# A change to a kernel

A Trainium2 kernel in raw Bass. Each change is traced through the code before it is run; then its result is given, and at the end why.

## The inputs

From the reference program:

~~~python
kernel_name = 'mk_cond_resid_d4_seqx_r8_0c6b38'
~~~

The reference program's inputs, by name, type and shape:

~~~text
x: float32 [32, 32, 256]
itok_B_0_7: int32 [32]
fside_8xS_0: float32 [8, 32]
itok_B_1_198: int32 [32]
itok_Bx257_0_4111: int32 [32, 257]
itok_B_37_3939: int32 [32]
itok_B_0_6: int32 [32]
L0_cond_weights: float32 [8, 32, 32]
L1_cond_weights: float32 [200, 32, 32]
L2_cond_Wq: float32 [256, 256]
L2_cond_Wk: float32 [128, 256]
L2_cond_Wv: float32 [128, 256]
L2_cond_Wo: float32 [256, 256]
L2_cond_q_norm_scale: float32 [32]
L2_cond_k_norm_scale: float32 [32]
L2_cond_k_blocks: float32 [4112, 4, 16, 32]
L2_cond_v_blocks: float32 [4112, 4, 16, 32]
L3_cond_W: float32 [256, 256]
L3_cond_A: float32 [8, 16, 256]
L3_cond_Bm: float32 [8, 256, 16]
L3_cond_scalings: float32 [8]
~~~

## The kernel

This version passes the check below.

~~~python
import concourse.bass as bass
from concourse import mybir
from contextlib import ExitStack
import numpy as np
B, T, D = 32, 32, 256
TOK = B * T
NT = TOK // 128
BT = 128 // T
S0, S1 = 8, 200
H, G, HD = 8, 4, 32
BLK, WIN, NBLK = 16, 128, 257
NPOOL = 16 * NBLK
NSLOT = (WIN - 1 + T + BLK - 2) // BLK + 1
NKEY = NSLOT * BLK
HK = NKEY // 2
BR = 128 // NSLOT
RT = (B + BR - 1) // BR
RP = [min(BR, B - j * BR) * NSLOT for j in range(RT)]
NR = B * NSLOT
NA, RANK = 8, 16
SCALE = 256.0 ** -0.5
EPS = 1e-6
BIG = float(2.0 ** 100)
MAGIC = 1.5 * 2.0 ** 23
TWO_PI_HI = 6.28125
TWO_PI_LO = float(2 * np.pi - 6.28125)
PI_SAFE = 3.1415925
COLS_A = [("batch_in_tile", BT), ("channel", 1), ("read_batch", RT * B), ("slot", RT), ("read_row", RT),
          ("write_batch", B), ("half", 1), ("write_row", 1), ("offset", 8), ("code", 1), ("adapter", 1),
          ("index", 1), ("group_parity", 2), ("inv_freq", 16), ("half_sign", 32), ("subject", 2), ("same_channel", 32), ("other_parity", 2)]
COLS_B = [("ident", 128), ("iota", 128), ("later", 128), ("distance", NKEY), ("same_token", 128)]
def columns(table):
    at, out = 0, {}
    for name, n in table:
        out[name] = (at, at + n)
        at += n
    return out, at
AT_A, WA = columns(COLS_A)
AT_B, WB = columns(COLS_B)
def constants():
    p = np.arange(128)
    v = {}
    v["batch_in_tile"] = (p[:, None] // T == np.arange(BT)[None]).astype(np.float32)
    v["channel"] = (p % 32)[:, None]
    rb = np.arange(RT)[None] * BR + p[:, None] // NSLOT
    v["read_batch"] = (rb[:, :, None] == np.arange(B)[None, None]).reshape(128, -1)
    v["slot"] = np.repeat((p % NSLOT)[:, None], RT, 1)
    v["read_row"] = rb * NBLK
    wb = (p % 64) // 2
    v["write_batch"] = wb[:, None] == np.arange(B)[None]
    v["half"] = (p % 2)[:, None]
    v["write_row"] = (wb * NBLK)[:, None]
    v["offset"] = 2 * np.arange(8)[None] + (p // 64)[:, None]
    v["code"] = ((p // T) * 2 + (p % T) // 16)[:, None]
    v["adapter"] = (p // RANK)[:, None]
    v["index"] = p[:, None]
    v["group_parity"] = ((p // 32) % 2)[:, None] == np.arange(2)[None]
    inv = 1.0 / np.float32(10000.0) ** (np.arange(16, dtype=np.float32) / np.float32(16))
    v["inv_freq"] = np.repeat(inv[None].astype(np.float32), 128, 0)
    v["half_sign"] = np.repeat(np.where(np.arange(32) < 16, 1.0, -1.0)[None], 128, 0)
    v["subject"] = p[:, None] // 32 + 4 * np.arange(2)[None]
    v["same_channel"] = (p[:, None] % 32) == np.arange(32)[None]
    v["other_parity"] = np.where((p // 64)[:, None] == np.arange(2)[None], 0.0, -100000.0)
    v["ident"] = p[:, None] == p[None]
    v["iota"] = np.repeat(p[None], 128, 0)
    v["later"] = (p[None] > p[:, None]) & (p[None] // 64 == p[:, None] // 64)
    c = np.arange(NKEY)
    v["distance"] = (c % NSLOT * BLK + c // NSLOT)[None] - (p % T)[:, None]
    v["same_token"] = (p[:, None] % T) == (p[None] % T)
    a = np.concatenate([v[n].astype(np.float32) for n, _ in COLS_A], 1)
    b = np.concatenate([v[n].astype(np.float32) for n, _ in COLS_B], 1)
    return np.ascontiguousarray(a), np.ascontiguousarray(b)
def build(nc, x, index_rows, fside, table, w0, w1, wqkvT_in, woT_in, norm_scales, kblocks, vblocks, w3T_in,
          aT_in, bT_in, scaling_rows, const_a, const_b, out):
    f32, bf16, i32 = mybir.dt.float32, mybir.dt.bfloat16, mybir.dt.int32
    ALU, ACT, AX = mybir.AluOpType, mybir.ActivationFunctionType, mybir.AxisListType
    x_rows = x.rearrange("(n b) t d -> (b t) n d", b=BT)
    out_rows = out.rearrange("(n b) t d -> (b t) n d", b=BT)
    table_rows = table.rearrange("b (n o) -> (b n) o", o=1)
    w1_rows = w1.rearrange("s c d -> (s c) d")
    k_rows = kblocks.rearrange("n g o d -> n (g o d)")
    v_rows = vblocks.rearrange("n g o d -> n (g o d)")
    ctx = ExitStack()
    with ctx:
        def sb(name, shape, dt=f32):
            return ctx.enter_context(nc.sbuf_tensor(name, shape, dt))
        def sem(name):
            return ctx.enter_context(nc.semaphore(name))
        ca = sb("ca", [128, WA])
        cb = sb("cb", [128, WB])
        def A_(name):
            return ca[:, AT_A[name][0]:AT_A[name][1]]
        def B_(name):
            return cb[:, AT_B[name][0]:AT_B[name][1]]
        ident = B_("ident")
        spread = sb("spread", [128, BT, 128], bf16)
        vec_i = sb("vec_i", [128, 4, B], i32)
        vec = sb("vec", [128, 4, B])
        tokv = sb("tokv", [128, 4, NT])
        idx1f = sb("idx1f", [128, NT])
        idx1 = sb("idx1", [128, NT], i32)
        rkv = sb("rkv", [128, 4, RT])
        ridx = sb("ridx", [128, RT], i32)
        rblk_i = sb("rblk_i", [128, RT], i32)
        rblk = sb("rblk", [128, RT])
        wtmp = sb("wtmp", [128, B])
        wkv = sb("wkv", [128, 8])
        widx = sb("widx", [128, 2], i32)
        wtab_i = sb("wtab_i", [128, 2], i32)
        wtab = sb("wtab", [128, 4])
        wrap = sb("wrap", [128, 8])
        wblk = sb("wblk", [128, 8])
        wlive = sb("wlive", [128, 8])
        dead = sb("dead", [128, 8])
        hot = sb("hot", [S0, B])
        bias_all = sb("bias_all", [128, NT, BT])
        bias = sb("bias", [128, NT])
        tok = sb("tok", [128, 6, NT])
        pos = sb("pos", [128, 2 * NT])
        trig = sb("trig", [128, 2, 2 * NT, 16])
        nscale = sb("nscale", [128, 2, HD])
        nsign = sb("nsign", [128, 2, HD])
        rope_c = sb("rope_c", [128, 2 * NT, HD])
        rope_s = sb("rope_s", [128, 2 * NT, HD])
        dist = sb("dist", [128, 2, NKEY])
        maskb = sb("maskb", [128, NT, NKEY], bf16)
        fside_sb = sb("fside_sb", [S0, BT, HD])
        scal = sb("scal", [128, 1])
        amask = sb("amask", [128, B])
        w0_sb = sb("w0_sb", [128, 2, 32])
        subj = sb("subj", [128, 2, B])
        wg = sb("wg", [128, NT, 32])
        xs = sb("xs", [128, NT, D])
        kz = sb("kz", [128, RT, BLK * 128])
        early = kz[:, :, :].rearrange("p j n -> p (j n)")
        bd = early[:, 0:2048].rearrange("p (m n q) -> p m n q", m=2, n=NT)
        ang = early[:, 4608:4864].rearrange("p (n i) -> p n i", n=2 * NT)
        turn = early[:, 4864:5376].rearrange("p (k n i) -> p k n i", k=2, n=2 * NT)
        red = early[:, 5376:5888].rearrange("p (k n i) -> p k n i", k=2, n=2 * NT)
        wqkvT = sb("wqkvT", [128, 2, 512])
        w3T = sb("w3T", [128, 2, D])
        abT = sb("abT", [128, 512])
        sq_a = sb("sq_a", [128, NT // 2, 384])
        ra = sb("ra", [128, 2, 12, HD])
        rb = sb("rb", [128, 2, 12, HD])
        ss = sb("ss", [128, 3, NT, 12])
        eps = sb("eps", [128, 1])
        ones_b = sb("ones_b", [128, 1], bf16)
        wlive16 = sb("wlive16", [128, BLK])
        qr = sb("qr", [128, NT, D])
        new = sb("new", [128, 8, 2, 128])
        kraw = sb("kraw", [128, RT, BLK * 128])
        vraw = sb("vraw", [128, RT, BLK * 128])
        keep = sb("keep", [128, RT, BLK])
        OH = sb("OH", [128, BLK, NR])
        KT = sb("KT", [128, B, NKEY])
        VT = sb("VT", [128, B, NKEY])
        kt = KT[:, :, :].rearrange("p b c -> p (b c)")
        xT = kt[:, 0:2048].rearrange("p (c t) -> p c t", c=2)
        xTo = kt[:, 2048:4096].rearrange("p (c o b i) -> p c o b i", c=2, o=BLK, b=B)
        perm = kt[:, 4096:5120].rearrange("p (n q) -> p n q", n=NT)
        sq_b = kt[:, 4096:4096 + NT // 2 * 384].rearrange("p (n q) -> p n q", n=NT // 2)
        def squares(n, count):
            return (sq_a, sq_b)[n // (NT // 2)][:, n % (NT // 2):n % (NT // 2) + count, :]
        vflat = VT[:, :, :].rearrange("p b c -> p (b c)")
        wrow = vflat[:, 1024:2048]
        eq = vflat[:, 2048:3072]
        ohb = OH[:, :, :].rearrange("p o r -> p (o r)").bitcast(bf16).rearrange("p (o r k) -> p o r k", o=BLK, k=2)
        rrow = vflat[:, 3456:3456 + NR]
        rtmp = eq[:, 0:RT * B].rearrange("p (j b) -> p j b", j=RT)
        pick4 = eq[:, 512:640].rearrange("p (v n b) -> p v n b", v=4, b=BT)
        pick0 = vflat[:, 3584:5632].rearrange("p (k n) -> p k n", k=2)
        vz, kzc = kz, vraw
        NQB = 4
        QB = early[:, 0:NQB * 1024].rearrange("p (k b g q) -> p k b g q", k=NQB, b=BT, g=2)
        kflat = kraw[:, :, :].rearrange("p j n -> p (j n)")
        def carve(at, n):
            return kflat[:, at:at + n], at + n
        P_, at = carve(0, 3 * 2 * NKEY)
        P = P_.rearrange("p (k g c) -> p k g c", k=3, g=2)
        PT_, at = carve(at, 2 * 512)
        PT = PT_.rearrange("p (k n) -> p k n", k=2)
        V2_, at = carve(at, 4 * 256)
        V2 = V2_.rearrange("p (k n) -> p k n", k=4)
        QT_, at = carve(at, B * 2 * T)
        QT = QT_.rearrange("p (b q) -> p b q", b=B)
        woT_, at = carve(at, 2 * D)
        woT = woT_.rearrange("p (h o) -> p h o", h=2)
        x3T_, at = carve(at, 256)
        x3T = x3T_.rearrange("p (c t) -> p c t", c=2)
        xam, at = carve(at, 128)
        oT = sb("oT", [128, 2, 128])
        nmax = sb("nmax", [128, B, 2])
        rsum = sb("rsum", [128, B, 2])
        rinv = sb("rinv", [128, B, 2])
        bank = [ctx.enter_context(nc.psum_tensor(f"bank{i}", [128, 512], f32)) for i in range(8)]
        s_vec = sem("s_vec")
        s_ca = sem("s_ca")
        s_cb = sem("s_cb")
        s_x = [sem("s_x0"), sem("s_x1")]
        s_w0 = sem("s_w0")
        s_small = sem("s_small")
        s_wqkv = sem("s_wqkv")
        s_w3 = sem("s_w3")
        s_g1 = sem("s_g1")
        s_rt = sem("s_rt")
        s_wt = sem("s_wt")
        s_k = sem("s_k")
        s_v = sem("s_v")
        s_out = sem("s_out")
        v_idx1 = sem("v_idx1")
        v_pick0 = sem("v_pick0")
        v_idxt = sem("v_idxt")
        v_ridx = sem("v_ridx")
        v_hot = sem("v_hot")
        v_perm = sem("v_perm")
        v_bd = sem("v_bd")
        v_angles = sem("v_angles")
        v_mask = sem("v_mask")
        v_blk = sem("v_blk")
        v_oh = sem("v_oh")
        v_keep = sem("v_keep")
        v_x1 = sem("v_x1")
        v_x2 = sem("v_x2")
        v_zread = sem("v_zread")
        v_sums = sem("v_sums")
        v_mid = sem("v_mid")
        v_dist = sem("v_dist")
        v_rope = sem("v_rope")
        v_max = sem("v_max")
        v_v2 = sem("v_v2")
        v_norm = sem("v_norm")
        v_x3 = sem("v_x3")
        v_xam = sem("v_xam")
        v_fin = sem("v_fin")
        v_chain = sem("v_chain")
        g_ones = sem("g_ones")
        v_live = sem("v_live")
        a_oh = sem("a_oh")
        p_hit = sem("p_hit")
        s_wo = sem("s_wo")
        g_zk = sem("g_zk")
        g_zv = sem("g_zv")
        g_qb = sem("g_qb")
        a_ot = sem("a_ot")
        a_x3t = sem("a_x3t")
        a_same = sem("a_same")
        a_trig = sem("a_trig")
        a_wrow = sem("a_wrow")
        a_xt = sem("a_xt")
        a_sq = sem("a_sq")
        a_root = sem("a_root")
        a_z = sem("a_z")
        a_dist = sem("a_dist")
        a_qt = sem("a_qt")
        a_t1 = sem("a_t1")
        a_exp = sem("a_exp")
        a_pt = sem("a_pt")
        p_pick = sem("p_pick")
        p_bias = sem("p_bias")
        p_l0 = sem("p_l0")
        p_l1 = sem("p_l1")
        p_xt = sem("p_xt")
        p_idx = sem("p_idx")
        p_z = sem("p_z")
        p_qt = sem("p_qt")
        p_t1 = sem("p_t1")
        p_s = sem("p_s")
        p_v2 = sem("p_v2")
        p_pt = sem("p_pt")
        p_o = sem("p_o")
        p_y = sem("p_y")
        p_x3t = sem("p_x3t")
        p_xa = sem("p_xa")
        p_h = sem("p_h")
        PICK_BANK = [0, 1]
        L0_BANK = [3, 4]
        L1_BANK = [5, 6]
        XT_BANK = [7, 2]
        Z_BANK = [4, 5, 6]
        QT_BANK = [0, 1]
        T1_BANK = [2, 3, 7, 4, 5, 6]
        S_BANK = [0, 1, 2]
        PT_BANK = [3, 4]
        V2_BANK, O_BANK, TAIL_BANK = 5, 6, 7
        NT1 = 2 * BLK
        HITS = {0: range(0, 4), 1: range(4, 8), 2: range(8, 12), 3: range(12, 16)}
        def t1_dst(k):
            return (VT if k < BLK else KT)[:, :, NSLOT * (k % BLK):NSLOT * (k % BLK) + NSLOT]
        def t1_src(k):
            return bank[T1_BANK[k % 6]][:, 0:NR].rearrange("p (b s) -> p b s", b=B)
        OH_DVE = 12
        def clear_args(dst, raw, j):
            r = RP[j]
            return (dst[0:r, j, :].rearrange("p (o g d) -> p g o d", g=G, o=BLK),
                    raw[0:r, j, :].rearrange("p (g o d) -> p g o d", g=G, o=BLK),
                    keep[0:r, j, :].unsqueeze(1).unsqueeze(3).broadcast_to([r, G, BLK, HD]))
        block = ctx.enter_context(nc.Block())
        @block.sync
        def _(sp):
            sp.dma_start(vec_i[:, :, :], index_rows.partition_broadcast(128)).then_inc(s_vec, 16)
            sp.dma_start(ca[:, :], const_a).then_inc(s_ca, 16)
            sp.dma_start(w0_sb[:, :, :], w0.rearrange("(k s) c d -> (s c) k d", k=2)).then_inc(s_w0, 16)
            sp.dma_start(fside_sb[:, :, :], fside.rearrange("s (a d) -> s a d", a=1).broadcast_to([S0, BT, HD]))\
                .then_inc(s_w0, 16)
            sp.dma_start(xs[:, 0:4, :], x_rows[:, 0:4, :]).then_inc(s_x[0], 16)
            sp.dma_start(xs[:, 4:8, :], x_rows[:, 4:8, :]).then_inc(s_x[1], 16)
            sp.dma_start(cb[:, :], const_b).then_inc(s_cb, 16)
            sp.dma_start(wqkvT[:, :, :], wqkvT_in).then_inc(s_wqkv, 16)
            sp.dma_start(nscale[:, :, :], norm_scales.partition_broadcast(128)).then_inc(s_small, 16)
            sp.dma_start(scal[:, :], scaling_rows).then_inc(s_small, 16)
            sp.dma_start(w3T[:, :, :], w3T_in).then_inc(s_w3, 16)
            sp.dma_start(abT[:, 0:256].rearrange("p (c n) -> p c n", c=2), aT_in).then_inc(s_w3, 16)
            sp.dma_start(abT[:, 256:512], bT_in).then_inc(s_w3, 16)
            sp.wait_ge(g_zk, RT)
            sp.dma_start(woT[:, :, :], woT_in).then_inc(s_wo, 16)
            for n in range(NT):
                sp.wait_ge(v_fin, n + 1)
                sp.dma_start(out_rows[:, n, :], xs[:, n, :]).then_inc(s_out, 16)
            sp.wait_ge(s_out, 16 * NT)
        @block.gpsimd
        def _(pool):
            pool.memset(eps[:, :], HD * EPS).then_inc(g_ones, 1)
            pool.memset(ones_b[:, :], 1.0).then_inc(g_ones, 1)
            def gather(dst, src, idx, done):
                pool.indirect_dma_start(out=dst, out_offset=None, in_=src,
                                        in_offset=bass.IndirectOffsetOnAxis(ap=idx, axis=0)).then_inc(done, 16)
            pool.wait_ge(v_idx1, 1)
            for n in range(NT):
                gather(wg[:, n, :], w1_rows, idx1[:, n:n + 1], s_g1)
            pool.wait_ge(v_idxt, 1)
            for j in range(RT):
                gather(rblk_i[0:RP[j], j:j + 1], table_rows, ridx[0:RP[j], j:j + 1], s_rt)
            for j in range(2):
                gather(wtab_i[:, j:j + 1], table_rows, widx[:, j:j + 1], s_wt)
            pool.wait_ge(s_rt, 16 * RT)
            for j in range(RT):
                gather(kraw[0:RP[j], j, :], k_rows, rblk_i[0:RP[j], j:j + 1], s_k)
            for j in range(RT):
                gather(vraw[0:RP[j], j, :], v_rows, rblk_i[0:RP[j], j:j + 1], s_v)
            pool.wait_ge(v_keep, 1)
            pool.wait_ge(a_trig, 1)
            for raw, dst, landed, done in ((vraw, vz, s_v, g_zv), (kraw, kzc, s_k, g_zk)):
                pool.wait_ge(landed, 16 * RT)
                if dst is kzc:
                    pool.wait_ge(g_zv, RT)
                for j in range(RT):
                    pool.tensor_tensor(*clear_args(dst, raw, j), ALU.mult).then_inc(done, 1)
            pool.wait_ge(p_t1, BLK)
            pool.wait_ge(a_qt, NT)
            for n in range(NT):
                if n >= NQB:
                    pool.wait_ge(p_s, BT * (n - NQB + 1))
                for g in range(G):
                    src = QT[:, BT * n:BT * n + BT, :]
                    pool.tensor_tensor(QB[:, n % NQB, :, g // 2, 64 * (g % 2):64 * (g % 2) + 64], src,
                                       A_("batch_in_tile")[:, g:g + 1].unsqueeze(2).broadcast_to([128, BT, 2 * T]),
                                       ALU.mult).then_inc(g_qb, 1)
        @block.scalar
        def _(act):
            act.wait_ge(s_ca, 16)
            act.wait_ge(s_cb, 16)
            for b in range(BT):
                nc.scalar.activation(spread[:, b, :], B_("same_token"), ACT.Copy,
                                     scale=A_("batch_in_tile")[:, b:b + 1]).then_inc(a_same, 1)
            act.wait_ge(p_idx, 1)
            for h in range(2):
                nc.scalar.activation(wrow[:, 512 * h:512 * h + 512], bank[h][:, :], ACT.Copy).then_inc(a_wrow, 1)
            nc.scalar.activation(rrow, bank[3][:, 0:NR], ACT.Copy).then_inc(a_wrow, 1)
            for n in range(NT):
                act.wait_ge(p_xt, n + 1)
                nc.scalar.activation(xT[:, :, 128 * n:128 * n + 128],
                                     bank[XT_BANK[n % 2]][:, 0:256].rearrange("p (c t) -> p c t", c=2),
                                     ACT.Copy).then_inc(a_xt, 1)
                nc.scalar.activation(xTo[:, :, :, BT * n:BT * n + BT, :].rearrange("p c o b i -> p c o (b i)"),
                                     bank[XT_BANK[n % 2]][:, 256:512].rearrange("p (c o e) -> p c o e", c=2, o=BLK),
                                     ACT.Copy).then_inc(a_xt, 1)
            act.wait_ge(v_angles, 1)
            nc.scalar.activation(trig[:, :, :, :], red[:, :, :, :], ACT.Sin).then_inc(a_trig, 1)
            act.wait_ge(v_live, 1)
            for o in range(OH_DVE, BLK):
                nc.scalar.activation(OH[:, o, :], rrow, ACT.Square, bias=wlive16[:, o:o + 1], scale=-1.0)\
                    .then_inc(a_oh, 1)
            for o in range(OH_DVE, BLK):
                act.wait_ge(a_oh, o - OH_DVE + 1)
                nc.scalar.activation(OH[:, o, :], OH[:, o, :], ACT.Relu, bias=1.0, scale=-1.0).then_inc(a_oh, 1)
            def queries_out(n):
                act.wait_ge(p_qt, n + 1)
                src = bank[QT_BANK[n % 2]][:, 0:256].rearrange("p (h b t) -> p b h t", h=2, b=BT)
                dst = QT[:, BT * n:BT * n + BT, :].rearrange("p b (h t) -> p b h t", h=2)
                nc.scalar.activation(dst, src, ACT.Copy).then_inc(a_qt, 1)
            def root(m):
                act.wait_ge(v_sums, m + 1)
                nc.scalar.activation(ss[:, 1, 2 * m:2 * m + 2, :], ss[:, 0, 2 * m:2 * m + 2, :], ACT.Sqrt,
                                     bias=eps[:, 0:1]).then_inc(a_root, 1)
            act.wait_ge(g_ones, 2)
            for n in range(NT):
                if n >= 4 and n % 2 == 0:
                    root(n // 2 - 2)
                act.wait_ge(p_z, n + 1)
                z = bank[Z_BANK[n % 3]]
                nc.scalar.activation(squares(n, 1), z[:, 0:384].unsqueeze(1), ACT.Square).then_inc(a_sq, 1)
                nc.scalar.activation(qr[:, n, :], z[:, 0:256], ACT.Copy).then_inc(a_z, 1)
                nc.scalar.activation(new[:, n, :, :], z[:, 256:512].rearrange("p (k q) -> p k q", k=2), ACT.Copy)\
                    .then_inc(a_z, 1)
            root(NT // 2 - 2)
            for k in range(NT1):
                if k == 3:
                    root(NT // 2 - 1)
                if k == BLK:
                    act.wait_ge(g_zk, RT)
                    act.wait_ge(v_sums, NT // 2)
                if k >= BLK and k % 2 == 0:
                    queries_out((k - BLK) // 2)
                act.wait_ge(p_t1, k + 1)
                nc.scalar.activation(t1_dst(k), t1_src(k), ACT.Copy).then_inc(a_t1, 1)
                if k >= BLK and k % 2 == 0:
                    n = (k - BLK) // 2
                    act.wait_ge(v_mid, 1)
                    if n >= 2:
                        act.wait_ge(v_dist, n - 1)
                    nc.scalar.activation(dist[:, n % 2, :], B_("distance"), ACT.Square, bias=tok[:, 5, n:n + 1])\
                        .then_inc(a_dist, 1)
            def pt_out(b):
                act.wait_ge(p_pt, b + 1)
                if b >= 2:
                    act.wait_ge(p_o, b - 1)
                nc.scalar.activation(PT[0:HK, b % 2, :], bank[PT_BANK[b % 2]][0:HK, :], ACT.Copy).then_inc(a_pt, 1)
            def heads_out(n):
                act.wait_ge(p_o, BT * n + BT)
                if n >= 1:
                    act.wait_ge(p_y, n)
                nc.scalar.activation(oT[:, :, :].rearrange("p h (b t) -> p b h t", b=BT),
                                     bank[O_BANK][:, 0:256].rearrange("p (b h t) -> p b h t", b=BT, h=2),
                                     ACT.Copy).then_inc(a_ot, 1)
            def x3_out(n):
                act.wait_ge(p_x3t, n + 1)
                nc.scalar.activation(x3T[:, :, :], bank[TAIL_BANK][:, 0:256].rearrange("p (c t) -> p c t", c=2),
                                     ACT.Copy).then_inc(a_x3t, 1)
            for i in range(B + 6):
                if i < B:
                    act.wait_ge(v_max, i + 1)
                    if i >= 3:
                        act.wait_ge(p_pt, i - 2)
                    for g in range(2):
                        nc.scalar.activation(P[:, i % 3, g, :], bank[S_BANK[i % 3]][:, NKEY * g:NKEY * g + NKEY],
                                             ACT.Exp, bias=nmax[:, i, g:g + 1], scale=SCALE,
                                             accum_out=rsum[:, i, g:g + 1]).then_inc(a_exp, 1)
                if 2 <= i < B + 2:
                    pt_out(i - 2)
                if i >= 6 and (i - 6) % BT == 0:
                    heads_out((i - 6) // BT)
                if i >= 8 and (i - 8) % BT == 0:
                    x3_out((i - 8) // BT)
        @block.vector
        def _(dve):
            V = nc.vector
            chain = [0]
            def link(ins):
                chain[0] += 1
                ins.then_inc(v_chain, 1)
                dve.wait_ge(v_chain, chain[0])
            def blocks_of(dst, src):
                link(V.tensor_scalar(dst, src, (1.0 - BLK) / 2, 1.0 / BLK, ALU.add, ALU.mult))
                link(V.tensor_scalar(dst, dst, MAGIC, None, ALU.add))
                link(V.tensor_scalar(dst, dst, MAGIC, None, ALU.subtract))
            dve.wait_ge(s_vec, 16)
            dve.wait_ge(s_ca, 16)
            link(V.tensor_copy(vec[:, :, :], vec_i[:, :, :]))
            link(V.tensor_tensor(pick4[:, :, :, :], vec[:, :, :].rearrange("p v (n b) -> p v n b", b=BT),
                                 A_("batch_in_tile").unsqueeze(1).unsqueeze(1).broadcast_to([128, 4, NT, BT]),
                                 ALU.mult))
            link(V.tensor_reduce(tokv[:, :, :], pick4[:, :, :, :], AX.X, ALU.add))
            link(V.tensor_scalar(idx1f[:, :], tokv[:, 1, :], 32.0, A_("channel"), ALU.mult, ALU.add))
            V.tensor_copy(idx1[:, :], idx1f[:, :]).then_inc(v_idx1, 1)
            for k in range(2):
                picked = V.tensor_scalar(subj[:, k, :], vec[:, 0, :], A_("subject")[:, k:k + 1], None, ALU.is_equal)
            link(picked)
            for h in range(2):
                b = slice(B // 2 * h, B // 2 * h + B // 2)
                V.tensor_tensor(pick0[:, :, 512 * h:512 * h + 512].rearrange("p k (b c) -> p k b c", c=32),
                                subj[:, :, b].unsqueeze(3).broadcast_to([128, 2, B // 2, 32]),
                                A_("same_channel").unsqueeze(1).unsqueeze(1).broadcast_to([128, 2, B // 2, 32]),
                                ALU.mult).then_inc(v_pick0, 1)
            V.tensor_scalar(hot[:, :], vec[0:S0, 0, :], A_("index")[0:S0, :], None, ALU.is_equal).then_inc(v_hot, 1)
            link(V.tensor_tensor(rtmp[:, :, :], A_("read_batch").rearrange("p (j b) -> p j b", j=RT),
                                 vec[:, 2, :].unsqueeze(1).broadcast_to([128, RT, B]), ALU.mult))
            link(V.tensor_reduce(rkv[:, 0, :], rtmp[:, :, :], AX.X, ALU.add))
            link(V.tensor_scalar(rkv[:, 1, :], rkv[:, 0, :], float(1 - WIN), 0.0, ALU.add, ALU.max))
            blocks_of(rkv[:, 2, :], rkv[:, 1, :])
            link(V.tensor_tensor(rkv[:, 0, :], rkv[:, 2, :], A_("slot"), ALU.add))
            V.tensor_tensor(ridx[:, :], rkv[:, 0, :], A_("read_row"), ALU.add)
            link(V.tensor_tensor(wtmp[:, :], A_("write_batch"), vec[:, 2, :], ALU.mult))
            link(V.tensor_reduce(wkv[:, 0:1], wtmp[:, :], AX.X, ALU.add))
            blocks_of(wkv[:, 2:3], wkv[:, 0:1])
            link(V.scalar_tensor_tensor(wkv[:, 1:2], wkv[:, 2:3], float(-BLK), wkv[:, 0:1], ALU.mult, ALU.add))
            link(V.tensor_tensor(wkv[:, 3:4], wkv[:, 2:3], A_("half"), ALU.add))
            link(V.tensor_tensor(wkv[:, 4:5], wkv[:, 3:4], A_("write_row"), ALU.add))
            V.tensor_copy(widx[:, 0:1], wkv[:, 4:5])
            V.tensor_scalar(widx[:, 1:2], wkv[:, 4:5], 1.0, None, ALU.add).then_inc(v_idxt, 1)
            def block_diagonal(m, h, src):
                n = slice(4 * h, 4 * h + 4)
                V.tensor_tensor(bd[:, m, n, :].rearrange("p n (b d) -> p n b d", b=BT),
                                src.unsqueeze(2).broadcast_to([128, 4, BT, 32]),
                                A_("batch_in_tile").unsqueeze(1).unsqueeze(3).broadcast_to([128, 4, BT, 32]),
                                ALU.mult).then_inc(v_bd, 1)
            def picked_weights(h):
                dve.wait_ge(p_pick, h + 1)
                block_diagonal(0, h, bank[PICK_BANK[h]][:, 0:128].rearrange("p (n d) -> p n d", n=4))
            picked_weights(0)
            link(V.tensor_scalar(tok[:, 0, :], tokv[:, 2, :], A_("channel"), None, ALU.add))
            blocks_of(tok[:, 2, :], tok[:, 0, :])
            link(V.scalar_tensor_tensor(tok[:, 1, :], tok[:, 2, :], float(-BLK), tok[:, 0, :], ALU.mult, ALU.add))
            link(V.tensor_scalar(tok[:, 2, :], tok[:, 1, :], 8.0, A_("code"), ALU.mult, ALU.add))
            picked_weights(1)
            dve.wait_ge(p_bias, 1)
            link(V.tensor_tensor(bias_all[:, :, :], bank[2][:, 0:B].rearrange("p (n b) -> p n b", b=BT),
                                 A_("batch_in_tile").unsqueeze(1).broadcast_to([128, NT, BT]), ALU.mult))
            link(V.tensor_reduce(bias[:, :], bias_all[:, :, :], AX.X, ALU.add))
            V.tensor_scalar(wrap[:, :], A_("offset"), wkv[:, 1:2], None, ALU.is_lt)
            V.tensor_copy(pos[:, 0:NT], tok[:, 0, :])
            link(V.tensor_scalar(wkv[:, 5:6], wkv[:, 3:4], float(BLK), None, ALU.mult))
            link(V.scalar_tensor_tensor(pos[:, NT:2 * NT], wrap[:, :], float(BLK), A_("offset"), ALU.mult, ALU.add))
            link(V.tensor_scalar(pos[:, NT:2 * NT], pos[:, NT:2 * NT], wkv[:, 5:6], None, ALU.add))
            def add_mix0(g):
                dve.wait_ge(p_l0, g + 1)
                for n in (2 * g, 2 * g + 1):
                    V.scalar_tensor_tensor(xs[:, n, :], bank[L0_BANK[g % 2]][:, 256 * (n % 2):256 * (n % 2) + 256],
                                           bias[:, n:n + 1], xs[:, n, :], ALU.add, ALU.add).then_inc(v_x1, 1)
            def add_mix1(g):
                dve.wait_ge(p_l1, g + 1)
                V.tensor_tensor(xs[:, 2 * g:2 * g + 2, :],
                                bank[L1_BANK[g % 2]][:, :].rearrange("p (n d) -> p n d", n=2),
                                xs[:, 2 * g:2 * g + 2, :], ALU.add).then_inc(v_x2, 1)
            add_mix0(0)
            dve.wait_ge(s_g1, 16 * NT)
            block_diagonal(1, 0, wg[:, 0:4, :])
            add_mix0(1)
            block_diagonal(1, 1, wg[:, 4:8, :])
            add_mix0(2)
            dve.wait_ge(s_cb, 16)
            for n in range(NT // 2):
                V.tensor_scalar(perm[:, n, :], B_("iota"), tok[:, 2, n:n + 1], None, ALU.is_equal).then_inc(v_perm, 1)
            add_mix0(3)
            dve.wait_ge(s_wt, 32)
            dve.wait_ge(s_rt, 16 * RT)
            link(V.tensor_copy(wtab[:, 0:2], wtab_i[:, :]))
            V.tensor_copy(rblk[0:RP[0], 0:2], rblk_i[0:RP[0], 0:2])
            link(V.tensor_tensor(wtab[:, 2:3], wtab[:, 1:2], wtab[:, 0:1], ALU.subtract))
            V.tensor_copy(rblk[0:RP[2], 2:3], rblk_i[0:RP[2], 2:3]).then_inc(v_blk, 1)
            V.tensor_scalar(wblk[:, :], wrap[:, :], wtab[:, 2:3], wtab[:, 0:1], ALU.mult, ALU.add).then_inc(v_blk, 1)
            add_mix1(0)
            for n in range(NT // 2, NT):
                V.tensor_scalar(perm[:, n, :], B_("iota"), tok[:, 2, n:n + 1], None, ALU.is_equal).then_inc(v_perm, 1)
            add_mix1(1)
            dve.wait_ge(a_wrow, 3)
            eq3 = eq.rearrange("p (j q) -> p j q", j=8)
            for j in range(8):
                struck = V.scalar_tensor_tensor(eq3[:, j, :], wrow[:, 128 * j:128 * j + 128], wblk[:, j:j + 1],
                                                B_("later"), ALU.is_equal, ALU.mult, accum_out=dead[:, j:j + 1])
            link(struck)
            add_mix1(2)
            link(V.scalar_tensor_tensor(wlive[:, :], dead[:, :], -10000.0, wblk[:, :], ALU.mult, ALU.add))
            V.tensor_tensor(wlive16[:, :].rearrange("p (j k) -> p j k", k=2),
                            wlive[:, :].unsqueeze(2).broadcast_to([128, 8, 2]),
                            A_("other_parity").unsqueeze(1).broadcast_to([128, 8, 2]), ALU.add).then_inc(v_live, 1)
            dve.wait_ge(v_live, 1)
            for o in range(OH_DVE):
                if o == 2:
                    add_mix1(3)
                V.tensor_scalar(OH[:, o, :], rrow, wlive16[:, o:o + 1], None, ALU.is_equal).then_inc(v_oh, 1)
            link(V.tensor_tensor(ang[:, :, :], pos[:, :].unsqueeze(2).broadcast_to([128, 2 * NT, 16]),
                                 A_("inv_freq").unsqueeze(1).broadcast_to([128, 2 * NT, 16]), ALU.mult))
            for k in range(2):
                turned = V.tensor_scalar(turn[:, k, :, :], ang[:, :, :], float(1 / (2 * np.pi)), 0.25 * k,
                                         ALU.mult, ALU.add)
            link(turned)
            link(V.tensor_scalar(turn[:, :, :, :], turn[:, :, :, :], MAGIC, None, ALU.add))
            link(V.tensor_scalar(turn[:, :, :, :], turn[:, :, :, :], MAGIC, None, ALU.subtract))
            for k in range(2):
                reduced = V.scalar_tensor_tensor(red[:, k, :, :], turn[:, k, :, :], -TWO_PI_HI, ang[:, :, :],
                                                 ALU.mult, ALU.add)
            link(reduced)
            link(V.scalar_tensor_tensor(red[:, :, :, :], turn[:, :, :, :], -TWO_PI_LO, red[:, :, :, :],
                                        ALU.mult, ALU.add))
            link(V.tensor_scalar(red[:, 1, :, :], red[:, 1, :, :], float(np.pi / 2), None, ALU.add))
            V.tensor_scalar(red[:, :, :, :], red[:, :, :, :], PI_SAFE, -PI_SAFE, ALU.min, ALU.max)\
                .then_inc(v_angles, 1)
            dve.wait_ge(p_hit, BLK * RT)
            V.tensor_scalar(keep[0:RP[0], 0:2, :], bank[0][0:RP[0], 0:2 * BLK].rearrange("p (j o) -> p j o", j=2),
                            -1.0, 1.0, ALU.mult, ALU.add)
            V.tensor_scalar(keep[0:RP[2], 2, :], bank[0][0:RP[2], 2 * BLK:3 * BLK], -1.0, 1.0, ALU.mult, ALU.add)\
                .then_inc(v_keep, 1)
            dve.wait_ge(v_keep, 1)
            dve.wait_ge(s_small, 32)
            dve.wait_ge(a_trig, 1)
            link(V.tensor_scalar(nscale[:, :, :], nscale[:, :, :], 1.0, float(HD) ** 0.5, ALU.add, ALU.mult))
            link(V.tensor_tensor(nsign[:, :, :], nscale[:, :, :],
                                 A_("half_sign").unsqueeze(1).broadcast_to([128, 2, HD]), ALU.mult))
            for k in range(2):
                t = slice(NT * k, NT * k + NT)
                for f, (dst, sc) in enumerate(((rope_s, nsign), (rope_c, nscale))):
                    last = V.tensor_tensor(
                        dst[:, t, :].rearrange("p n (h i) -> p n h i", h=2),
                        trig[:, f, t, :].unsqueeze(2).broadcast_to([128, NT, 2, 16]),
                        sc[:, k, :].rearrange("p (h i) -> p h i", h=2).unsqueeze(1).broadcast_to([128, NT, 2, 16]),
                        ALU.mult)
            link(last)
            def sum_squares(m):
                dve.wait_ge(a_sq, 2 * m + 2)
                V.tensor_reduce(ss[:, 0, 2 * m:2 * m + 2, :], squares(2 * m, 2).rearrange("p n (h d) -> p n h d", h=12),
                                AX.X, ALU.add).then_inc(v_sums, 1)
            sum_squares(0)
            for m in range(NT // 2):
                t, u = slice(2 * m, 2 * m + 2), slice(NT + 2 * m, NT + 2 * m + 2)
                dve.wait_ge(a_z, 4 * m + 4)
                if m >= 1:
                    dve.wait_ge(v_rope, 2 * m)
                zq = qr[:, t, :].rearrange("p n (h d) -> p n h d", h=H)
                zk = new[:, t, 0, :].rearrange("p n (h d) -> p n h d", h=G)
                for r, table in ((ra, rope_c), (rb, rope_s)):
                    V.tensor_tensor(r[:, :, 0:H, :], zq, table[:, t, :].unsqueeze(2).broadcast_to([128, 2, H, HD]),
                                    ALU.mult)
                    rotated = V.tensor_tensor(r[:, :, H:12, :], zk,
                                              table[:, u, :].unsqueeze(2).broadcast_to([128, 2, G, HD]), ALU.mult)
                rotated.then_inc(v_zread, 1)
                if m < NT // 2 - 1:
                    sum_squares(m + 1)
                dve.wait_ge(v_zread, m + 1)
                half_turn = "p n h (k i) -> p (n h) k i"
                V.tensor_tensor(ra[:, :, :, :].rearrange(half_turn, k=2), ra[:, :, :, :].rearrange(half_turn, k=2),
                                rb[:, :, :, :].rearrange(half_turn, k=2)[:, :, ::-1, :], ALU.add)
                dve.wait_ge(a_root, m + 1)
                link(V.reciprocal(ss[:, 2, t, :], ss[:, 1, t, :]))
                for n in (2 * m, 2 * m + 1):
                    rotated = V.tensor_tensor(qr[:, n, :].rearrange("p (h g d) -> p g h d", h=2, g=G),
                                              ra[:, n % 2, 0:H, :].rearrange("p (g h) d -> p g h d", h=2),
                                              ss[:, 2, n, 0:H].rearrange("p (g h) -> p g h", h=2).unsqueeze(3)
                                              .broadcast_to([128, G, 2, HD]), ALU.mult)
                rotated.then_inc(v_rope, 1)
                V.tensor_tensor(new[:, t, 0, :].rearrange("p n (h d) -> p n h d", h=G), ra[:, :, H:12, :],
                                ss[:, 2, t, H:12].unsqueeze(3).broadcast_to([128, 2, G, HD]), ALU.mult)\
                    .then_inc(v_rope, 1)
            link(V.tensor_scalar(tok[:, 1, :], tokv[:, 2, :], float(1 - WIN), 0.0, ALU.add, ALU.max))
            blocks_of(tok[:, 3, :], tok[:, 1, :])
            link(V.scalar_tensor_tensor(tok[:, 4, :], tok[:, 3, :], float(BLK), tokv[:, 2, :], ALU.mult, ALU.subtract))
            V.tensor_scalar(tok[:, 5, :], tok[:, 4, :], WIN / 2 - 0.5, None, ALU.add).then_inc(v_mid, 1)
            for n in range(NT):
                dve.wait_ge(a_dist, n + 1)
                V.tensor_scalar(maskb[:, n, :], dist[:, n % 2, :], (WIN / 2) ** 2, -BIG, ALU.is_gt, ALU.mult)\
                    .then_inc(v_dist, 1)
            V.tensor_scalar(amask[:, :], vec[:, 3, :], A_("adapter"), scal[:, 0:1], ALU.is_equal, ALU.mult)\
                .then_inc(v_mask, 1)
            tail = bank[TAIL_BANK]
            def normalise(b):
                dve.wait_ge(a_exp, 2 * (b + 1))
                link(V.reciprocal(rinv[:, b, :], rsum[:, b, :]))
                for g in range(2):
                    V.tensor_scalar(P[:, b % 3, g, :], P[:, b % 3, g, :], rinv[:, b, g:g + 1], None, ALU.mult)\
                        .then_inc(v_norm, 1)
            def add_attention(n):
                dve.wait_ge(p_y, n + 1)
                V.tensor_tensor(xs[:, n, :], tail[:, 0:256], xs[:, n, :], ALU.add).then_inc(v_x3, 1)
            def pick_adapter(n):
                dve.wait_ge(p_xa, n + 1)
                V.tensor_tensor(xam[:, :].rearrange("p (b t) -> p b t", b=BT),
                                tail[:, 256:384].rearrange("p (b t) -> p b t", b=BT),
                                amask[:, BT * n:BT * n + BT].unsqueeze(2).broadcast_to([128, BT, T]),
                                ALU.mult).then_inc(v_xam, 1)
            def add_last(n):
                dve.wait_ge(p_h, n + 1)
                V.tensor_tensor(xs[:, n, :], tail[:, 0:256], xs[:, n, :], ALU.add).then_inc(v_fin, 1)
            for i in range(B + 7):
                if i < B:
                    dve.wait_ge(p_s, i + 1)
                    link(V.tensor_reduce(nmax[:, i, :], bank[S_BANK[i % 3]][:, 0:2 * NKEY]
                                         .rearrange("p (g c) -> p g c", g=2), AX.X, ALU.max))
                    V.tensor_scalar(nmax[:, i, :], nmax[:, i, :], -SCALE, None, ALU.mult).then_inc(v_max, 1)
                if 1 <= i < B + 1:
                    normalise(i - 1)
                if i < B and i % 2 == 0:
                    dve.wait_ge(p_v2, i // 2 + 1)
                    if i >= 4:
                        dve.wait_ge(p_o, i - 2)
                    V.tensor_copy(V2[0:HK, i % 4:i % 4 + 2, :],
                                  bank[V2_BANK][0:HK, :].rearrange("p (b n) -> p b n", b=2)).then_inc(v_v2, 1)
                n, r = (i - 7) // BT, (i - 7) % BT
                if n >= 0:
                    if r == 0:
                        add_attention(n)
                    if r == 2:
                        pick_adapter(n)
                    if r == 3:
                        add_last(n)
        @block.tensor
        def _(pe):
            M = nc.tensor.matmul
            X = nc.tensor.transpose
            def half(w, c, h):
                return w[:, h, 128 * c:128 * c + 128]
            pe.wait_ge(s_w0, 32)
            for h in range(2):
                pe.wait_ge(v_pick0, h + 1)
                for n in range(4):
                    for k in range(2):
                        last = M(bank[PICK_BANK[h]][:, 32 * n:32 * n + 32],
                                 pick0[:, k, 512 * h + 128 * n:512 * h + 128 * n + 128], w0_sb[:, k, :],
                                 start=(k == 0), stop=(k == 1))
                last.then_inc(p_pick, 1)
            pe.wait_ge(v_hot, 1)
            M(bank[2][:, 0:B], fside_sb[:, :, :].rearrange("s a d -> s (a d)"), hot[:, :], start=True, stop=True)\
                .then_inc(p_bias, 1)
            def spread_block_numbers():
                pe.wait_ge(s_cb, 16)
                pe.wait_ge(v_blk, 2)
                for j in range(8):
                    X(bank[j // 4][:, 128 * (j % 4):128 * (j % 4) + 128], wblk[:, j:j + 1].broadcast_to([128, 128]), ident)
                for j in range(RT):
                    last = X(bank[3][:, BR * NSLOT * j:BR * NSLOT * j + RP[j]],
                             rblk[0:RP[j], j:j + 1].broadcast_to([RP[j], 128]), ident[0:RP[j], 0:RP[j]])
                last.then_inc(p_idx, 1)
            for m, (banks, done, added) in enumerate(((L0_BANK, p_l0, v_x1), (L1_BANK, p_l1, v_x2))):
                for g in range(4):
                    pe.wait_ge(v_bd, 2 * m + g // 2 + 1)
                    if m == 0:
                        pe.wait_ge(s_x[g // 2], 16)
                        if g >= 2:
                            pe.wait_ge(v_x1, 2 * (g - 1))
                    else:
                        pe.wait_ge(v_x1, 2 * (g + 1))
                        if g >= 2:
                            pe.wait_ge(v_x2, g - 1)
                        if g == 2:
                            spread_block_numbers()
                    for n in (2 * g, 2 * g + 1):
                        last = M(bank[banks[g % 2]][:, 256 * (n % 2):256 * (n % 2) + 256], bd[:, m, n, :],
                                 xs[:, n, :], start=True, stop=True)
                    last.then_inc(done, 1)
            pe.wait_ge(v_perm, NT)
            for n in range(NT):
                pe.wait_ge(v_x2, n // 2 + 1)
                if n >= 2:
                    pe.wait_ge(a_xt, 2 * (n - 1))
                else:
                    pe.wait_ge(v_x1, NT)
                for c in range(2):
                    X(bank[XT_BANK[n % 2]][:, 128 * c:128 * c + 128], half(xs, c, n), ident)
                for c in range(2):
                    last = M(bank[XT_BANK[n % 2]][:, 256 + 128 * c:384 + 128 * c], half(xs, c, n),
                             perm[:, n, :], start=True, stop=True, is_transpose=True)
                last.then_inc(p_xt, 1)
            def queries(n):
                pe.wait_ge(v_rope, 2 * (n // 2) + 1)
                if n >= 2:
                    pe.wait_ge(a_qt, n - 1)
                for h in range(2):
                    last = X(bank[QT_BANK[n % 2]][:, 128 * h:128 * h + 128],
                             qr[:, n, 128 * h:128 * h + 128], ident)
                last.then_inc(p_qt, 1)
            pe.wait_ge(s_wqkv, 16)
            pe.wait_ge(a_xt, 2 * NT)
            for n in range(NT):
                if n in HITS:
                    pe.wait_ge(g_ones, 2)
                    for o in HITS[n]:
                        if o < OH_DVE:
                            pe.wait_ge(v_oh, o + 1)
                        else:
                            pe.wait_ge(a_oh, BLK - OH_DVE + o - OH_DVE + 1)
                        for j in range(RT):
                            M(bank[0][0:RP[j], BLK * j + o:BLK * j + o + 1],
                              ohb[:, o, BR * NSLOT * j:BR * NSLOT * j + RP[j], 1], ones_b[:, :],
                              start=True, stop=True).then_inc(p_hit, 1)
                if n >= 3:
                    pe.wait_ge(a_z, 2 * (n - 2))
                z = bank[Z_BANK[n % 3]]
                for c in range(2):
                    M(z[:, 0:256], xT[:, c, 128 * n:128 * n + 128], wqkvT[:, c, 0:256], start=(c == 0), stop=(c == 1))
                for c in range(2):
                    last = M(z[:, 256:512], xTo[:, c, 2 * n:2 * n + 2, :, :].rearrange("p o b i -> p (o b i)"),
                             wqkvT[:, c, 256:512], start=(c == 0), stop=(c == 1))
                last.then_inc(p_z, 1)
            for k in range(NT1):
                kind, o = k // BLK, k % BLK
                clean = (vz, kzc)[kind]
                z = bank[T1_BANK[k % 6]]
                if k == 0:
                    pe.wait_ge(a_z, 2 * NT)
                if kind == 1 and o % 2 == 0:
                    queries(o // 2)
                    pe.wait_ge(v_rope, 2 * (o // 4) + 2)
                if k == 0:
                    pe.wait_ge(g_zv, RT)
                if k == BLK:
                    pe.wait_ge(g_zk, RT)
                if k >= 6:
                    pe.wait_ge(a_t1, k - 5)
                for j in range(RT):
                    M(z[:, BR * NSLOT * j:BR * NSLOT * j + RP[j]],
                      clean[0:RP[j], j, 128 * o:128 * o + 128], ident[0:RP[j], 0:RP[j]],
                      start=(j == 0), stop=False, is_transpose=True, skip_group_check=True)
                M(z[:, 0:NR], new[:, o // 2, 1 - kind, :], OH[:, o, :], start=False, stop=True,
                  skip_group_check=True).then_inc(p_t1, 1)
            tail = bank[TAIL_BANK]
            def scores(b):
                if b >= 3:
                    pe.wait_ge(a_exp, 2 * (b - 2))
                n = b // BT
                if b % BT == 0:
                    pe.wait_ge(g_qb, G * (n + 1))
                z = bank[S_BANK[b % 3]][:, 0:2 * NKEY].rearrange("p (g c) -> p g c", g=2)
                M(z, spread[:, b % BT, :], maskb[:, n, :].unsqueeze(1).broadcast_to([128, 2, NKEY]),
                  start=True, stop=False)
                for g in range(2):
                    last = M(z[:, g, :], QB[:, n % NQB, b % BT, g, :], KT[:, b, :], start=False, stop=(g == 1))
                last.then_inc(p_s, 1)
            def values(b):
                if b >= 2:
                    pe.wait_ge(v_v2, b // 2)
                for q in range(4):
                    last = X(bank[V2_BANK][0:HK, 128 * q:128 * q + 128],
                             VT[:, b + q // 2, HK * (q % 2):HK * (q % 2) + HK], ident)
                last.then_inc(p_v2, 1)
            def turn_probs(b):
                pe.wait_ge(v_norm, 2 * (b + 1))
                if b >= 2:
                    pe.wait_ge(a_pt, b - 1)
                for g in range(2):
                    for c in range(2):
                        q = 2 * g + c
                        last = X(bank[PT_BANK[b % 2]][0:HK, 128 * q:128 * q + 128],
                                 P[:, b % 3, g, HK * c:HK * c + HK], ident)
                last.then_inc(p_pt, 1)
            def weigh(b):
                pe.wait_ge(a_pt, b + 1)
                pe.wait_ge(v_v2, b // 2 + 1)
                if b % BT == 0 and b >= BT:
                    pe.wait_ge(a_ot, b // BT)
                for c in range(2):
                    for g in range(G):
                        last = M(bank[O_BANK][32 * g:32 * g + 32, 64 * (b % BT):64 * (b % BT) + 64],
                                 V2[0:HK, b % 4, 128 * c + 32 * g:128 * c + 32 * g + 32],
                                 PT[0:HK, b % 2, 128 * (2 * (g // 2) + c) + 64 * (g % 2):
                                    128 * (2 * (g // 2) + c) + 64 * (g % 2) + 64],
                                 start=(c == 0), stop=(c == 1))
                last.then_inc(p_o, 1)
            def project(n):
                pe.wait_ge(a_ot, n + 1)
                if n >= 1:
                    pe.wait_ge(v_fin, n)
                for h in range(2):
                    last = M(tail[:, 0:256], oT[:, h, :], woT[:, h, :], start=(h == 0), stop=(h == 1))
                last.then_inc(p_y, 1)
            def turn_x3(n):
                pe.wait_ge(v_x3, n + 1)
                for c in range(2):
                    last = X(tail[:, 128 * c:128 * c + 128], half(xs, c, n), ident)
                last.then_inc(p_x3t, 1)
            def adapter_in(n):
                pe.wait_ge(a_x3t, n + 1)
                for c in range(2):
                    last = M(tail[:, 256:384], abT[:, 128 * c:128 * c + 128], x3T[:, c, :],
                             start=(c == 0), stop=(c == 1))
                last.then_inc(p_xa, 1)
            def adapter_out(n):
                pe.wait_ge(v_xam, n + 1)
                for c in range(2):
                    M(tail[:, 0:256], x3T[:, c, :], w3T[:, c, :], start=(c == 0), stop=False)
                M(tail[:, 0:256], xam[:, :], abT[:, 256:512], start=False, stop=True).then_inc(p_h, 1)
            pe.wait_ge(v_mask, 1)
            pe.wait_ge(a_same, BT)
            pe.wait_ge(a_t1, NT1)
            pe.wait_ge(a_qt, NT)
            pe.wait_ge(s_w3, 48)
            pe.wait_ge(s_wo, 16)
            for i in range(B + 7):
                n, r = (i - 7) // BT, (i - 7) % BT
                if i < B:
                    scores(i)
                    if i % 2 == 0:
                        values(i)
                if n >= 0 and r == 2:
                    adapter_in(n)
                if n >= 0 and r == 3:
                    adapter_out(n)
                if 2 <= i < B + 2:
                    turn_probs(i - 2)
                if n >= 0 and r == 0:
                    project(n)
                if n >= 0 and r == 1:
                    turn_x3(n)
                if 3 <= i < B + 3:
                    weigh(i - 3)
def kernel(**inputs):
    import numpy as _np
    import concourse.bacc as _bacc
    from concourse import mybir as _mybir
    from concourse.bass_utils import run_bass_kernel_spmd as _run
    nc = _bacc.Bacc("TRN2", target_bir_lowering=False, num_devices=1)
    arrays, args = {}, []
    def give(name, a):
        a = _np.ascontiguousarray(a)
        name = "in_" + name
        arrays[name] = a
        args.append(nc.dram_tensor(name, a.shape, _mybir.dt.from_np(a.dtype), kind="ExternalInput").ap())
    def rows(w):
        return w.T.reshape(2, 128, w.shape[0]).transpose(1, 0, 2)
    i = inputs
    give("x", i["x"])
    give("index_rows", _np.stack([i["itok_B_0_7"], i["itok_B_1_198"], i["itok_B_37_3939"], i["itok_B_0_6"]]))
    give("fside", i["fside_8xS_0"])
    give("block_table", i["itok_Bx257_0_4111"])
    give("mix0_weights", i["L0_cond_weights"])
    give("mix1_weights", i["L1_cond_weights"])
    give("wqkvT", rows(_np.concatenate([i["L2_cond_Wq"], i["L2_cond_Wk"], i["L2_cond_Wv"]], 0)))
    give("woT", i["L2_cond_Wo"].reshape(D, G, 2, HD).transpose(1, 3, 2, 0).reshape(128, 2, D))
    give("norm_scales", _np.stack([i["L2_cond_q_norm_scale"], i["L2_cond_k_norm_scale"]]))
    give("k_blocks", i["L2_cond_k_blocks"])
    give("v_blocks", i["L2_cond_v_blocks"])
    give("w3T", rows(i["L3_cond_W"]))
    give("aT", rows(i["L3_cond_A"].reshape(NA * RANK, D)))
    give("bT", i["L3_cond_Bm"].transpose(0, 2, 1).reshape(NA * RANK, D))
    give("scaling_rows", _np.repeat(i["L3_cond_scalings"], RANK)[:, None])
    for name, a in zip(("const_a", "const_b"), constants()):
        give(name, a)
    args.append(nc.dram_tensor("out_0_dram", (B, T, D), _mybir.dt.float32, kind="ExternalOutput").ap())
    build(nc, *args)
    r = _run(nc, [arrays], core_ids=[0])
    return r.results[0]["out_0_dram"]
~~~

## The check

Each version is built for the chip and then run in the instruction-level simulator with its race detector on. The run must end, and the outputs must be finite and agree with the reference within bounds. A version can fail by a data race, a semaphore race, a deadlock, NaN or inf, wrong values, a read of memory that it has not written, or a refusal by the build. The simulator fills memory that was never written with NaN and refuses most reads of bytes that still belong to an earlier tile.

## Change 1, to the kernel above

~~~diff
--- before.py
+++ after.py
@@ -134,9 +134,6 @@
         kz = sb("kz", [128, RT, BLK * 128])
         early = kz[:, :, :].rearrange("p j n -> p (j n)")
         bd = early[:, 0:2048].rearrange("p (m n q) -> p m n q", m=2, n=NT)
-        ang = early[:, 4608:4864].rearrange("p (n i) -> p n i", n=2 * NT)
-        turn = early[:, 4864:5376].rearrange("p (k n i) -> p k n i", k=2, n=2 * NT)
-        red = early[:, 5376:5888].rearrange("p (k n i) -> p k n i", k=2, n=2 * NT)
         wqkvT = sb("wqkvT", [128, 2, 512])
         w3T = sb("w3T", [128, 2, D])
         abT = sb("abT", [128, 512])
@@ -170,6 +167,9 @@
         rtmp = eq[:, 0:RT * B].rearrange("p (j b) -> p j b", j=RT)
         pick4 = eq[:, 512:640].rearrange("p (v n b) -> p v n b", v=4, b=BT)
         pick0 = vflat[:, 3584:5632].rearrange("p (k n) -> p k n", k=2)
+        turn = vflat[:, 3840:4352].rearrange("p (k n i) -> p k n i", k=2, n=2 * NT)
+        red = vflat[:, 4352:4864].rearrange("p (k n i) -> p k n i", k=2, n=2 * NT)
+        ang = vflat[:, 4864:5120].rearrange("p (n i) -> p n i", n=2 * NT)
         vz, kzc = kz, vraw
         NQB = 4
         QB = early[:, 0:NQB * 1024].rearrange("p (k b g q) -> p k b g q", k=NQB, b=BT, g=2)
@@ -339,7 +339,6 @@
             for j in range(RT):
                 gather(vraw[0:RP[j], j, :], v_rows, rblk_i[0:RP[j], j:j + 1], s_v)
             pool.wait_ge(v_keep, 1)
-            pool.wait_ge(a_trig, 1)
             for raw, dst, landed, done in ((vraw, vz, s_v, g_zv), (kraw, kzc, s_k, g_zk)):
                 pool.wait_ge(landed, 16 * RT)
                 if dst is kzc:
@@ -375,8 +374,6 @@
                 nc.scalar.activation(xTo[:, :, :, BT * n:BT * n + BT, :].rearrange("p c o b i -> p c o (b i)"),
                                      bank[XT_BANK[n % 2]][:, 256:512].rearrange("p (c o e) -> p c o e", c=2, o=BLK),
                                      ACT.Copy).then_inc(a_xt, 1)
-            act.wait_ge(v_angles, 1)
-            nc.scalar.activation(trig[:, :, :, :], red[:, :, :, :], ACT.Sin).then_inc(a_trig, 1)
             act.wait_ge(v_live, 1)
             for o in range(OH_DVE, BLK):
                 nc.scalar.activation(OH[:, o, :], rrow, ACT.Square, bias=wlive16[:, o:o + 1], scale=-1.0)\
@@ -384,6 +381,8 @@
             for o in range(OH_DVE, BLK):
                 act.wait_ge(a_oh, o - OH_DVE + 1)
                 nc.scalar.activation(OH[:, o, :], OH[:, o, :], ACT.Relu, bias=1.0, scale=-1.0).then_inc(a_oh, 1)
+            act.wait_ge(v_angles, 1)
+            nc.scalar.activation(trig[:, :, :, :], red[:, :, :, :], ACT.Sin).then_inc(a_trig, 1)
             def queries_out(n):
                 act.wait_ge(p_qt, n + 1)
                 src = bank[QT_BANK[n % 2]][:, 0:256].rearrange("p (h b t) -> p b h t", h=2, b=BT)
~~~

### Trace

1. Hunks in order.
- `ang`, `turn`, `red` leave `early` (buffer `kz`, columns 4608:5888).
- They return as views of `vflat` (buffer `VT`): `turn` 3840:4352, `red` 4352:4864, `ang` 4864:5120.
- Pool loses `pool.wait_ge(a_trig, 1)` before clearing `vz` and `kzc`.
- On ACT the `v_angles` wait and the Sin into `trig` move from before `act.wait_ge(v_live, 1)` to after the `OH` Relu loop.

2. Sizes. NSLOT = 173//16+1 = 11, NKEY = 176, NR = 352, BR = 11, RT = 3, RP = 121, 121, 110. `VT` has 32*176 = 5632 columns. `turn` needs 2*16*16 = 512, `red` 512 and `ang` 256, which matches the slices. All are f32 SBUF views defined after `vflat`. No buffer grows.

3. Which other views share columns 3840:5120? `wrow` is 1024:2048, `eq` 2048:3072 (with `rtmp` and `pick4` inside), `rrow` 3456:3808. `rrow` ends 32 columns before `turn`. `pick0`, 3584:5632, covers all three new views, and so does `VT` itself.

4. Can DVE write `ang` while PE still reads `pick0`? PE reads it in the two pick passes, and the last matmul of h=1 brings `p_pick` to 2. `picked_weights(1)` holds DVE at `dve.wait_ge(p_pick, h + 1)`, i.e. 2, well before the `ang` product. The Trainium skill's TensorE page states that matmuls complete in program order, so every read is over. The DVE writes of `pick0` precede those reads through `v_pick0`.

5. Are the new views written before being read? `ang` is a full 128-partition product of `pos` and `inv_freq`, and is linked. `turn` gets k=0 and 1, with a link on the second; `red` likewise. The chain ends in the clamp with `v_angles`=1, and ACT waits for it before Sin. The clamp's inputs were linked, so no earlier DVE access to these columns is pending.

6. Can a `t1_dst` copy overwrite them too early? For k=0 it writes `VT[:, :, 0:11]`, columns 176b to 176b+10; b=22 gives 3872:3883, inside `turn`. k=7 and k=15 strike other strips, and all 16 together fill 176 columns per batch. The writer is ACT, after its own wait on `v_angles`, so DVE's uses are finished. Against Sin's read of `red`: Sin increments `a_trig`, DVE waits `a_trig` before `sum_squares(0)`, and ACT's `root(0)` waits `v_sums` 1 before any T1 copy. That closes the order by semaphores, beyond ACT's FIFO.

7. What did the removed Pool wait guard? Pool's `vz` writes fill `kz` columns 0:6144, which formerly held `red`. The remaining tenant is `bd` at 0:2048, read by PE in both mixes. Pool still waits `v_keep`, set after `p_hit` reaches 48 and after `add_mix1(3)` waited `p_l1` 4. Those reads are done. `kraw` and `vraw` never hold trig data; `kzc` still waits `g_zv` 3. No reader of `trig` depends on Pool, since DVE waits `a_trig` directly.

8. PE's T1 start loses an indirect link with `a_trig`. For k=0 it waits `a_z` 16, and ACT reaches those increments after Sin in its queue. T1 kind 0 reads `new[:, o // 2, 1, :]`, the V half, untouched by rotation. Kind 1 waits `v_rope` explicitly. The early banks 2, 3, 7, 4, 5, 6 retain their evacuation by `a_xt`, `a_wrow` and `a_z`.

9. Does the ACT move make a cycle? ACT waits `v_live`, emits `a_oh` to 8, then waits `v_angles`. DVE sets `v_live` first, then runs 12 `OH` rows, with `add_mix1(3)` at o=2 needing PE only, then the angles with no ACT wait. After that it waits `p_hit` 48. PE hits for n=0..2 need `v_oh`, and n=3 needs `a_oh` 5 to 8. The `a_z` wait of n=3 follows its hits. So `p_hit` completes, `v_keep` follows, Sin supplies `a_trig`, and squares flow. No cycle appears.

10. Do neighbours of the moved Sin clash? It reads `red` and writes `trig`; before it Relu touches only `OH`, after it ACT uses `squares`, `qr`, `new`. The input clamp to ±PI_SAFE is unchanged. Each semaphore keeps its single incrementing engine and its totals.

11. The riskiest new access is the storage of `red` in `VT`, which T1 copies overwrite; it is closed by `act.wait_ge(v_angles, 1)` and the `a_trig` to `v_sums` path. The forecast is a pass.

Verdict before the run: it passes the check (chance of passing: 95 in 100).

### Result

The version passed the check.

## Why change 1 passed

A near version failed with a data race:

~~~text
RaceCondition: Single-core race (core 0)
WRITE(VT) without proper synchronization with prior op READ(VT) which is Activation instruction #27, but this WRITE is only synchronized with Activation instructions through #7.
Prior Instruction I-236 : ACT Activation out=[dt.float32@OH_set+5280:[[5632, 128], [1, 352]]] in=[dt.float32@VT_set+3456:[[5632, 128], [1, 352]], dt.float32@wlive16_set+15:[[16, 128], [1, 1]], -1, 0] func=ActivationFunctionType.Square  update:S[a_oh]++1
[cut]
~~~

From that version to this one:

~~~diff
--- before.py
+++ after.py
@@ -168,7 +168,7 @@
         pick4 = eq[:, 512:640].rearrange("p (v n b) -> p v n b", v=4, b=BT)
         pick0 = vflat[:, 3584:5632].rearrange("p (k n) -> p k n", k=2)
-        turn = vflat[:, 3584:4096].rearrange("p (k n i) -> p k n i", k=2, n=2 * NT)
-        red = vflat[:, 4096:4608].rearrange("p (k n i) -> p k n i", k=2, n=2 * NT)
-        ang = vflat[:, 4608:4864].rearrange("p (n i) -> p n i", n=2 * NT)
+        turn = vflat[:, 3840:4352].rearrange("p (k n i) -> p k n i", k=2, n=2 * NT)
+        red = vflat[:, 4352:4864].rearrange("p (k n i) -> p k n i", k=2, n=2 * NT)
+        ang = vflat[:, 4864:5120].rearrange("p (n i) -> p n i", n=2 * NT)
         vz, kzc = kz, vraw
         NQB = 4
~~~

The likeliest place to break was the new home of `turn` beside `rrow` in `VT`. ACT reads `rrow` for `OH` rows 12 to 15 after `v_live`. DVE goes on to its own 12 rows and then `ang` and `turn`, with no wait on `a_oh`. Disjoint columns alone keep this right: `rrow = vflat[:, 3456:3456 + NR]`, NR = 352, ends at 3808, and `turn = vflat[:, 3840:4352]` starts 32 columns later.

The near version put `turn` at 3584:4096, so its k=0 half, 3584:3840, covered 224 columns of `rrow`. Its message names the reader: `VT_set+3456`, 352 wide, `wlive16_set+15`, Square. That is ACT instruction 4 + 3 + 16 + 4 = 27, the o = 15 row. DVE was ordered only through #7, the third `a_wrow` copy, by `dve.wait_ge(a_wrow, 3)`. The message as printed, which is cut, does not name the writing instruction; it is likely the first `turn` write. The deciding rule, that overlapping accesses on two engines, at least one of them a write, need an ordering, is in the message; the Trainium skill's overview page also calls unsynced access to the same memory a real hazard.

The old tenant `pick0` is closed by `picked_weights(1)` waiting for `p_pick` 2. The later T1 copies over `red` follow Sin through `a_trig` and `v_sums`.

On a chip. No chip run of this version is shown, and a pass in the simulator leaves that open.

The trace in hindsight. Step 3 decided it: "`rrow` ends 32 columns before `turn`", which recounts as 3840 − 3808 = 32. Step 11 calls the T1 copies over `red` the riskiest access; the near version's run shows the gap beside `rrow` mattered, and step 3 never says that ACT's reads there are unordered with DVE.

Step 7 is false where it says "The remaining tenant is `bd` at 0:2048": `QB` also lies in `early`, at 0:4096. Pool writes it only after `pool.wait_ge(p_t1, BLK)`, so its finding stands.

The recounts of RP 121, 121, 110, `p_hit` 48, `a_oh` 5 to 8 and `a_z` 16 agree. The pass settles, for the simulator, the doubts over the dropped Pool wait and the moved Sin.

To carry over. When scratch views are moved inside a shared buffer, compute the end of every neighbouring view and check which engine may still be reading it when the new view is first written. Here no semaphore orders DVE's `turn` write after ACT's `rrow` reads, so the column ranges must not meet.
